# A change to a kernel

A Trainium2 kernel in raw Bass. Each change is traced through the code before it is run; then its result is given, and at the end why.

## The inputs

The reference program's inputs, by name, type and shape:

~~~text
x: float32 [3125, 128]
src: int32 [103125]
dst: int32 [103125]
edge_type_32: int32 [103125]
edge_weight1: float32 [103125, 1]
L0_gnn_W: float32 [128, 128]
L0_gnn_att_src: float32 [8, 16]
L0_gnn_att_dst: float32 [8, 16]
L0_gnn_bias: float32 [128]
L1_gnn_weight: float32 [8, 128, 128]
L1_gnn_w_comp: float32 [32, 8]
L1_gnn_loop_weight: float32 [128, 128]
L1_gnn_h_bias: float32 [128]
~~~

## The kernel

This version passes the check below.

~~~python
from contextlib import ExitStack
import concourse.bass as bass
from concourse import mybir
P = 128
N, E, D, H, C, R, B = 3125, 103125, 128, 8, 16, 32, 8
TILE = 128
G = 8
NG = -(-E // (TILE * G)) // 2 * 2 + 1
T = NG * G
TT = T + 2 * G
NI = (NG - 1) // 2
W0, S0 = 32, 4
W1, S1 = 16, 2
NB = -(-N // P)
NP = NB * P
CB = 5
NC = NB // CB
CW = CB * P
ROW0 = D + H
HW = D + 2 * H
SPREAD = 60.0
EPS = 1e-5
SLOPE = 0.2
VS = 15
M2 = 32 + H
def build(nc, x, src_t, dst_t, typ_t, wgt_t, w_att, att_src, att_dst, bias0, basis,
          w_comp, w_loop, bias1, out):
    f32, i32 = mybir.dt.float32, mybir.dt.int32
    ALU, ACT, AX = mybir.AluOpType, mybir.ActivationFunctionType, mybir.AxisListType
    ctx = ExitStack()
    with ctx:
        def sb(name, shape, dt=f32):
            return ctx.enter_context(nc.sbuf_tensor(name, shape, dt))
        def sem(name):
            return ctx.enter_context(nc.semaphore(name))
        table0 = nc.dram_tensor("table0", (NP, ROW0), f32, kind="Internal").ap()
        table1 = nc.dram_tensor("table1", (NP, D), f32, kind="Internal").ap()
        coef_row = nc.dram_tensor("coef_row", (TILE, B), f32, kind="Internal").ap()
        src_i = sb("src_i", [P, TT], i32)
        dst_f = sb("dst_f", [P, TT])
        loc0 = sb("loc0", [P, TT])
        loc1 = sb("loc1", [P, TT])
        typ_f = sb("typ_f", [P, TT])
        wgt = sb("wgt", [P, TT])
        xs = sb("xs", [P, NB * D])
        h1T = sb("h1T", [P, NP])
        hwT = sb("hwT", [P, NP])
        big = sb("big", [P, B * NP])
        agg1 = big[:, :].rearrange("p (b n) -> p b n", b=B)
        aggT = big[:, 0:NP]
        denT = big[:, NP:2 * NP]
        winT = big[:, 2 * NP:3 * NP]
        dscT = big[:, 3 * NP:4 * NP]
        sscT = big[:, 4 * NP:5 * NP]
        maxT = big[:, 5 * NP:6 * NP]
        hw = big[:, 6 * NP:6 * NP + NB * HW].rearrange("p (b f) -> p b f", b=NB)
        ones = sb("ones", [P, P])
        ident = sb("ident", [P, P])
        iota_i = sb("iota_i", [P, W0], i32)
        iota = sb("iota", [P, W0])
        quad = sb("quad", [P, 4])
        head_of = sb("head_of", [P, H])
        head_to = sb("head_to", [H, P])
        pick = sb("pick", [M2, 2 * H])
        w_sb = sb("w_sb", [P, D])
        wT = sb("wT", [P, D])
        att_c = sb("att_c", [P, 2])
        att_m = sb("att_m", [P, 2 * H])
        wcat = sb("wcat", [P, HW])
        w_dd = sb("w_dd", [P, M2])
        w_ss = sb("w_ss", [P, M2])
        comp4 = sb("comp4", [P, B])
        comp_bd = sb("comp_bd", [P, 4, B])
        basis_sb = sb("basis_sb", [P, B, D])
        loop_sb = sb("loop_sb", [P, D])
        bias0_b = sb("bias0_b", [P, D])
        bias1_b = sb("bias1_b", [P, D])
        eps_t = sb("eps_t", [P, 1])
        smax = sb("smax", [M2, 1])
        smin = sb("smin", [M2, 1])
        bad = sb("bad", [P, 4])
        mark = sb("mark", [P, 5])
        flag_f = sb("flag_f", [1, 1])
        flag = sb("flag", [1, 1], i32)
        msum = sb("msum", [P, CB])
        vsum = sb("vsum", [P, CB])
        rinv = sb("rinv", [P, CB])
        rstd = sb("rstd", [P, CB])
        work = sb("work", [P, 2 * G * ROW0 + G * D + 2 * G * D])
        g0 = work[:, 0:2 * G * ROW0].rearrange("p (s t f) -> p s t f", s=2, t=G)
        msg = work[:, 2 * G * ROW0:2 * G * ROW0 + G * D].rearrange("p (t f) -> p t f", t=G)
        g1 = work[:, 0:2 * G * D].rearrange("p (s t f) -> p s t f", s=2, t=G)
        sel1 = work[:, 2 * G * ROW0:2 * G * ROW0 + 2 * G * D].rearrange("p (s t b w) -> p s t b w", s=2, t=G, b=B)
        LNW = CW
        xm = work[:, 0:LNW]
        hc = work[:, LNW:2 * LNW]
        hcT = work[:, 2 * LNW:3 * LNW]
        sq = work[:, 3 * LNW:4 * LNW]
        tmp = work[:, 4 * LNW:5 * LNW]
        stg = work[:, 5 * LNW:6 * LNW]
        xm3, hc3, hcT3, sq3, tmp3 = (v.rearrange("p (b f) -> p b f", b=CB) for v in (xm, hc, hcT, sq, tmp))
        basei = big[:, 5 * NP:5 * NP + TT].bitcast(i32)
        dst_i = big[:, 5 * NP + TT:5 * NP + 2 * TT].bitcast(i32)
        typ_i = big[:, 5 * NP + 2 * TT:5 * NP + 3 * TT].bitcast(i32)
        chk = big[:, 6 * NP + NB * HW:6 * NP + NB * HW + TT]
        gz, gm, gp = xm[0:H, 0:TILE], sq[0:H, 0:TILE], tmp[0:H, 0:TILE]
        gcb = msg.rearrange("p t f -> p (t f)")
        aggc = work[:, 0:2 * B * P].rearrange("p (s b n) -> p s b n", s=2, b=B)
        h1c = work[:, 2 * B * P:2 * B * P + 2 * P].rearrange("p (s n) -> p s n", s=2)
        outc = work[:, 2 * B * P + 2 * P:2 * B * P + 4 * P].rearrange("p (s n) -> p s n", s=2)
        first = sb("first", [1, TT], i32)
        idx = sb("idx", [P, 2, G], i32)
        oh = sb("oh", [P, 2, G, W0])
        ohT = sb("ohT", [P, 2, P])
        awin = sb("awin", [M2, 2, 4, W0])
        bdw = sb("bdw", [P, 2, 4, 2 * H])
        zt = sb("zt", [P, G, H])
        lt = sb("lt", [P, G, H])
        pt = sb("pt", [P, 2, G, H])
        oh1 = sb("oh1", [P, G, W1])
        coef = sb("coef", [P, G, B])
        dstg = sb("dstg", [H, CW])
        mstg = sb("mstg", [M2, CW])
        pself = sb("pself", [P, CB, H])
        zself = sb("zself", [P, CB, H])
        rself = sb("rself", [P, CB, H])
        ps = ctx.enter_context(nc.psum_tensor("ps", [P, 8 * 512], f32))
        def at(start, size):
            return slice(start, start + size) if isinstance(start, int) else bass.ds(start, size)
        def bank(k, cols, off=0):
            return ps[:, k * 512 + off:k * 512 + off + cols]
        s_const = sem("s_const")
        s_edges = sem("s_edges")
        s_x = sem("s_x")
        s_src = sem("s_src")
        s_gset = sem("s_gset")
        s_vset = sem("s_vset")
        s_pset = sem("s_pset")
        s_flag = sem("s_flag")
        s_hc = sem("s_hc")
        s_sqrt = sem("s_sqrt")
        s_var = sem("s_var")
        s_hcp = sem("s_hcp")
        s_hcT = sem("s_hcT")
        s_prj = sem("s_prj")
        s_prjc = sem("s_prjc")
        s_sc = sem("s_sc")
        s_scc = sem("s_scc")
        s_prT = sem("s_prT")
        s_prTc = sem("s_prTc")
        s_tab0 = sem("s_tab0")
        s_prep = sem("s_prep")
        got0 = [sem("got0_a"), sem("got0_b")]
        got1 = [sem("got1_a"), sem("got1_b")]
        s_idx = sem("s_idx")
        s_oh = sem("s_oh")
        s_ohp = sem("s_ohp")
        s_ohT = sem("s_ohT")
        s_awin = sem("s_awin")
        s_winp = sem("s_winp")
        s_bdw = sem("s_bdw")
        s_ade = sem("s_ade")
        s_log = sem("s_log")
        s_p = sem("s_p")
        s_msg = sem("s_msg")
        s_agg = sem("s_agg")
        s_v0 = sem("s_v0")
        s_a0 = sem("s_a0")
        s_l0 = sem("s_l0")
        s_idx1 = sem("s_idx1")
        s_oe = sem("s_oe")
        s_oep = sem("s_oep")
        s_oeT = sem("s_oeT")
        s_cop = sem("s_cop")
        s_sel = sem("s_sel")
        s_agg1 = sem("s_agg1")
        s_a1 = sem("s_a1")
        s_v1 = sem("s_v1")
        s_l1 = sem("s_l1")
        s_mst = sem("s_mst")
        s_mtp = sem("s_mtp")
        s_mlog = sem("s_mlog")
        s_mp = sem("s_mp")
        s_vm = sem("s_vm")
        s_vs = sem("s_vs")
        s_h1p = sem("s_h1p")
        s_h1T = sem("s_h1T")
        s_tab1 = sem("s_tab1")
        s_zero = sem("s_zero")
        s_fst = sem("s_fst")
        s_fp = sem("s_fp")
        s_fo = sem("s_fo")
        s_out = [sem("s_out_a"), sem("s_out_b")]
        s_gv = sem("s_gv")
        s_gz = sem("s_gz")
        s_gp = sem("s_gp")
        s_gb = sem("s_gb")
        s_gc = sem("s_gc")
        s_gw = sem("s_gw")
        s_gr = sem("s_gr")
        s_gu = sem("s_gu")
        block = ctx.enter_context(nc.Block())
        def groups(eng, step):
            step(0, 0, 1)
            with eng.Fori(0, NI) as i:
                step(i * 2 + 1, 1, i + 1)
                step(i * 2 + 2, 0, i + 2)
        CONST_DMAS = 11
        EDGE_DMAS = 5
        @block.sync
        def _(sp):
            sp.dma_start(xs[:, :].rearrange("p (b f) -> p b f", b=NB),
                         x.rearrange("(b p) f -> p b f", p=P)).then_inc(s_x, 16)
            sp.dma_start(w_sb[:], w_att).then_inc(s_const, 16)
            sp.dma_start(att_c[:, 0:1], att_src.rearrange("h (c o) -> (h c) o", o=1)).then_inc(s_const, 16)
            sp.dma_start(att_c[:, 1:2], att_dst.rearrange("h (c o) -> (h c) o", o=1)).then_inc(s_const, 16)
            sp.dma_start(src_i[:], src_t).then_inc(s_src, 16)
            sp.dma_start(dst_i, dst_t).then_inc(s_edges, 16)
            sp.dma_start(basei, dst_t[0, :].partition_broadcast(P)).then_inc(s_edges, 16)
            sp.dma_start(first[:], dst_t[0:1, :]).then_inc(s_edges, 16)
            sp.dma_start(typ_i, typ_t).then_inc(s_edges, 16)
            sp.dma_start(wgt[:], wgt_t).then_inc(s_edges, 16)
            for q in range(4):
                sp.dma_start(comp4[32 * q:32 * q + R, :], w_comp).then_inc(s_const, 16)
            sp.dma_start(basis_sb[:], basis.rearrange("b d f -> d b f")).then_inc(s_const, 16)
            sp.dma_start(loop_sb[:], w_loop).then_inc(s_const, 16)
            sp.dma_start(bias0_b[:], bias0.partition_broadcast(P)).then_inc(s_const, 16)
            sp.dma_start(bias1_b[:], bias1.partition_broadcast(P)).then_inc(s_const, 16)
            with sp.Fori(0, NC) as c:
                sp.wait_ge(s_prjc, c + 1)
                sp.dma_start(table0[bass.ds(c * CW, CW), :].rearrange("(b p) f -> p b f", p=P),
                             hw[:, bass.ds(c * CB, CB), 0:ROW0]).then_inc(s_tab0, 16)
            with sp.Fori(0, NC) as c:
                sp.wait_ge(s_hc, c + NC + 1)
                sp.dma_start(table1[bass.ds(c * CW, CW), :].rearrange("(b p) f -> p b f", p=P),
                             hc.rearrange("p (b f) -> p b f", b=CB)).then_inc(s_tab1, 16)
            sp.wait_ge(s_flag, 1)
            general = sp.value_load(flag[0:1, 0:1], min_val=0, max_val=1)
            with sp.If(general > 0):
                with sp.Fori(0, T) as t:
                    sp.wait_ge(s_gc, t + 1)
                    sp.dma_start(coef_row, coef[:, 0, :]).then_inc(s_gw, 16)
                    sp.wait_ge(s_gw, t * 16 + 16)
                    sp.dma_start(msg.rearrange("p t f -> p (t f)"),
                                 coef_row.rearrange("(o e) b -> o (e b)", o=1)[0].partition_broadcast(P)
                                 ).then_inc(s_gr, 16)
            def store(n, s):
                sp.wait_ge(s_fo, n + 3)
                sp.dma_start(out[bass.ds(n * P, P), :] if not isinstance(n, int) else out[n * P:n * P + P, :],
                             outc[:, s, :]).then_inc(s_out[s], 16)
            with sp.Fori(0, NB // 2) as i:
                store(i * 2, 0)
                store(i * 2 + 1, 1)
            store(NB - 1, 0)
            sp.wait_ge(s_out[0], 16 * (NB // 2 + 1))
            sp.wait_ge(s_out[1], 16 * (NB // 2))
        @block.gpsimd
        def _(pool):
            nc.gpsimd.iota(iota_i[:], pattern=[[1, W0]], base=0, channel_multiplier=0).then_inc(s_gset, 1)
            nc.gpsimd.memset(ones[:], 1.0).then_inc(s_gset, 1)
            pool.wait_ge(s_gset, 2)
            nc.gpsimd.affine_select(out=ident[:], in_=ones[:], pattern=[[-1, P]], base=0, channel_multiplier=1,
                                    compare_op=ALU.is_equal, fill=0.0).then_inc(s_gset, 1)
            nc.gpsimd.affine_select(out=quad[:], in_=ones[:, 0:4], pattern=[[-32, 4]], base=0,
                                    channel_multiplier=1, compare_op=ALU.is_ge, fill=0.0).then_inc(s_gset, 1)
            nc.gpsimd.affine_select(out=head_of[:], in_=ones[:, 0:H], pattern=[[-C, H]], base=0,
                                    channel_multiplier=1, compare_op=ALU.is_ge, fill=0.0).then_inc(s_gset, 1)
            nc.gpsimd.affine_select(out=head_to[:], in_=ones[0:H, :], pattern=[[1, P]], base=0,
                                    channel_multiplier=-C, compare_op=ALU.is_ge, fill=0.0).then_inc(s_gset, 1)
            nc.gpsimd.affine_select(out=pick[:, 0:H], in_=ones[0:M2, 0:H], pattern=[[-1, H]], base=0,
                                    channel_multiplier=1, compare_op=ALU.is_equal, fill=0.0).then_inc(s_gset, 1)
            nc.gpsimd.affine_select(out=pick[:, H:2 * H], in_=ones[0:M2, 0:H], pattern=[[-1, H]], base=-32,
                                    channel_multiplier=1, compare_op=ALU.is_equal, fill=0.0).then_inc(s_gset, 1)
            pool.wait_ge(s_gset, 8)
            nc.gpsimd.affine_select(out=quad[:], in_=quad[:], pattern=[[32, 4]], base=31,
                                    channel_multiplier=-1, compare_op=ALU.is_ge, fill=0.0).then_inc(s_gset, 1)
            nc.gpsimd.affine_select(out=head_of[:], in_=head_of[:], pattern=[[C, H]], base=C - 1,
                                    channel_multiplier=-1, compare_op=ALU.is_ge, fill=0.0).then_inc(s_gset, 1)
            nc.gpsimd.affine_select(out=head_to[:], in_=head_to[:], pattern=[[-1, P]], base=C - 1,
                                    channel_multiplier=C, compare_op=ALU.is_ge, fill=0.0).then_inc(s_gset, 1)
            nc.gpsimd.memset(aggT, 0.0).then_inc(s_gset, 1)
            nc.gpsimd.memset(denT[0:H], 0.0).then_inc(s_gset, 1)
            nc.gpsimd.memset(winT[0:M2], 0.0).then_inc(s_gset, 1)
            pool.wait_ge(s_flag, 1)
            general = pool.value_load(flag[0:1, 0:1], min_val=0, max_val=1)
            def gathers(table, g, got, staged):
                def step(gi, s, nth):
                    pool.wait_ge(staged, gi + 1)
                    pool.nop(nofuse=True)
                    for t in range(G):
                        nc.gpsimd.indirect_dma_start(
                            out=g[:, s, t, :], out_offset=None, in_=table,
                            in_offset=bass.IndirectOffsetOnAxis(ap=idx[:, s, t:t + 1], axis=0),
                        ).then_inc(got[s], 16)
                groups(pool, step)
            pool.wait_ge(s_tab0, 16 * NC)
            with pool.If(general < 1):
                gathers(table0, g0, got0, s_idx)
            pool.wait_ge(s_tab1, 16 * NC)
            with pool.If(general < 1):
                gathers(table1, g1, got1, s_idx1)
        @block.scalar
        def _(act):
            with act.Fori(0, NC) as c:
                act.wait_ge(s_var, c + 1)
                nc.scalar.activation(rstd[:], vsum[:], ACT.Sqrt, bias=eps_t[:], scale=1.0 / D).then_inc(s_sqrt, 1)
                act.wait_ge(s_hcp, c + 1)
                nc.scalar.copy(hcT, bank(0, CW)).then_inc(s_hcT, 1)
                act.wait_ge(s_prj, c + 1)
                nc.scalar.copy(hw[:, bass.ds(c * CB, CB), :],
                               ps[:, 1024:1024 + CB * 256].rearrange("p (b f) -> p b f", b=CB)[:, :, 0:HW]
                               ).then_inc(s_prjc, 1)
                act.wait_ge(s_prT, c + 1)
                nc.scalar.copy(hwT[:, bass.ds(c * CW, CW)], bank(5, CW)).then_inc(s_prTc, 1)
            act.wait_ge(s_src, 16)
            act.wait_ge(s_flag, 1)
            general = act.value_load(flag[0:1, 0:1], min_val=0, max_val=1)
            def stage(gi, s, staged):
                nc.scalar.copy(idx[:, s, :], src_i[:, at(gi * G, G)]).then_inc(staged, 1)
            def windows(gi):
                for k in range(2):
                    n0 = act.value_load(first[0:1, at(gi * G + k * S0, 1)], min_val=0, max_val=N)
                    last = nc.scalar.copy(awin[:, k, :, :],
                                          winT[0:M2, bass.ds(n0, W0)].unsqueeze(1).to_broadcast([M2, 4, W0]))
                last.then_inc(s_awin, 1)
            def transposed(gi, ready, done):
                act.wait_ge(ready, gi + 1)
                nc.scalar.copy(ohT[:].rearrange("p s e -> p (s e)"), bank(0, 2 * P)).then_inc(done, 1)
            def attention(gi, s, nth):
                act.wait_ge(s_ade, gi + 1)
                windows(gi + 1)
                act.wait_ge(s_log, gi + 1)
                nc.scalar.activation(pt[:, s], zt[:], ACT.Exp).then_inc(s_p, 1)
                transposed(gi + 1, s_ohp, s_ohT)
                act.wait_ge(s_msg, gi + 1)
                stage(gi + 2, s, s_idx)
            with act.If(general < 1):
                stage(0, 0, s_idx)
                stage(1, 1, s_idx)
                act.wait_ge(s_prep, 1)
                windows(0)
                transposed(0, s_ohp, s_ohT)
                groups(act, attention)
            with act.If(general > 0):
                with act.Fori(0, T) as t:
                    act.wait_ge(s_gz, t + 1)
                    nc.scalar.activation(gp, gz, ACT.Exp).then_inc(s_gp, 1)
            act.wait_ge(s_l0, 1)
            with act.Fori(0, NC) as c:
                act.wait_ge(s_vm, c * 9 + 1)
                nc.scalar.copy(stg, aggT[:, bass.ds(c * CW, CW)]).then_inc(s_mst, 1)
                nc.scalar.copy(dstg[:], denT[0:H, bass.ds(c * CW, CW)]).then_inc(s_mst, 1)
                nc.scalar.copy(mstg[32:M2, :], winT[32:M2, bass.ds(c * CW, CW)]).then_inc(s_mst, 1)
                act.wait_ge(s_mlog, c + 1)
                nc.scalar.activation(pself[:], zself[:], ACT.Exp).then_inc(s_mp, 1)
                act.wait_ge(s_var, c + NC + 1)
                nc.scalar.activation(rstd[:], vsum[:], ACT.Sqrt, bias=eps_t[:], scale=1.0 / D).then_inc(s_sqrt, 1)
                act.wait_ge(s_h1p, c + 1)
                nc.scalar.copy(h1T[:, bass.ds(c * CW, CW)], bank(0, CW)).then_inc(s_h1T, 1)
            def relational(gi, s, nth):
                transposed(gi + 1, s_oep, s_oeT)
                act.wait_ge(s_agg1, gi + 1)
                stage(gi + 2, s, s_idx1)
            with act.If(general < 1):
                stage(0, 0, s_idx1)
                stage(1, 1, s_idx1)
                transposed(0, s_oep, s_oeT)
                groups(act, relational)
            act.wait_ge(s_l1, 1)
            def stage_block(n, s):
                act.wait_ge(s_fp, n + 1)
                nc.scalar.copy(aggc[:, s], agg1[:, :, bass.ds(n * P, P)] if not isinstance(n, int)
                               else agg1[:, :, n * P:n * P + P]).then_inc(s_fst, 1)
                nc.scalar.copy(h1c[:, s], h1T[:, bass.ds(n * P, P)] if not isinstance(n, int)
                               else h1T[:, n * P:n * P + P]).then_inc(s_fst, 1)
            with act.Fori(0, NB // 2) as i:
                stage_block(i * 2, 0)
                stage_block(i * 2 + 1, 1)
            stage_block(NB - 1, 0)
        @block.vector
        def _(dve):
            def layernorm(c, chunk):
                xv = xs[:, bass.ds(c * CW, CW)].rearrange("p (b f) -> p b f", b=CB)
                base = chunk * 4
                nc.vector.tensor_reduce(out=msum[:], in_=xv, axis=AX.X, op=ALU.add).then_inc(s_vs, 1)
                dve.wait_ge(s_vs, base + 1)
                nc.vector.scalar_tensor_tensor(out=xm3, in0=msum[:].unsqueeze(2).to_broadcast([P, CB, D]),
                                               scalar=-1.0 / D, in1=xv, op0=ALU.mult, op1=ALU.add).then_inc(s_vs, 1)
                dve.wait_ge(s_vs, base + 2)
                nc.vector.tensor_tensor(out=sq3, in0=xm3, in1=xm3, op=ALU.mult).then_inc(s_vs, 1)
                dve.wait_ge(s_vs, base + 3)
                nc.vector.tensor_reduce(out=vsum[:], in_=sq3, axis=AX.X, op=ALU.add).then_inc(s_var, 1)
                dve.wait_ge(s_sqrt, chunk + 1)
                nc.vector.reciprocal(rinv[:], rstd[:]).then_inc(s_vs, 1)
                dve.wait_ge(s_vs, base + 4)
                nc.vector.scalar_tensor_tensor(out=hc3, in0=xm3, scalar=0.0,
                                               in1=rinv[:].unsqueeze(2).to_broadcast([P, CB, D]),
                                               op0=ALU.max, op1=ALU.mult).then_inc(s_hc, 1)
            nc.vector.memset(eps_t[:], EPS).then_inc(s_vset, 1)
            nc.vector.memset(w_dd[:], 0.0).then_inc(s_vset, 1)
            nc.vector.memset(w_ss[:], 0.0).then_inc(s_vset, 1)
            nc.vector.memset(bad[:], 0.0).then_inc(s_vset, 1)
            dve.wait_ge(s_gset, 14)
            dve.wait_ge(s_const, 16 * CONST_DMAS)
            nc.vector.tensor_copy(iota[:], iota_i[:]).then_inc(s_vset, 1)
            for k in range(2):
                nc.vector.tensor_tensor(out=att_m[:, k * H:k * H + H], in0=head_of[:],
                                        in1=att_c[:, k:k + 1].to_broadcast([P, H]), op=ALU.mult).then_inc(s_vset, 1)
            nc.vector.tensor_tensor(out=comp_bd[:], in0=quad[:].unsqueeze(2).to_broadcast([P, 4, B]),
                                    in1=comp4[:].unsqueeze(1).to_broadcast([P, 4, B]), op=ALU.mult).then_inc(s_vset, 1)
            nc.vector.tensor_copy(wcat[:, 0:D], w_sb[:]).then_inc(s_vset, 1)
            dve.wait_ge(s_pset, 1)
            nc.vector.tensor_copy(wT[:], bank(0, P)).then_inc(s_vset, 1)
            dve.wait_ge(s_pset, 2)
            nc.vector.tensor_copy(wcat[:, D:HW], bank(1, 2 * H)).then_inc(s_vset, 1)
            for k in (0, 32):
                nc.vector.tensor_copy(w_ss[:, k:k + H], bank(1, H)).then_inc(s_vset, 1)
                nc.vector.tensor_copy(w_dd[:, k:k + H], bank(1, H, H)).then_inc(s_vset, 1)
            dve.wait_ge(s_edges, 16 * EDGE_DMAS)
            nc.vector.tensor_copy(dst_f[:], dst_i).then_inc(s_vset, 1)
            nc.vector.tensor_copy(typ_f[:], typ_i).then_inc(s_vset, 1)
            for loc, sh in ((loc0, S0), (loc1, S1)):
                nc.vector.tensor_tensor(
                    out=loc[:].rearrange("p (k j) -> p k j", j=sh), in0=dst_i.rearrange("p (k j) -> p k j", j=sh),
                    in1=basei.rearrange("p (k j) -> p k j", j=sh)[:, :, 0:1].to_broadcast([P, TT // sh, sh]),
                    op=ALU.subtract).then_inc(s_vset, 1)
            dve.wait_ge(s_vset, VS + 4)
            nc.vector.tensor_scalar(out=chk, in0=loc0[:], scalar1=0.0, scalar2=None, op0=ALU.is_lt).then_inc(s_vset, 1)
            for n, (loc, lim, op) in enumerate(((loc0, W0 - 1.0, ALU.is_gt), (loc1, 0.0, ALU.is_lt),
                                                (loc1, W1 - 1.0, ALU.is_gt))):
                dve.wait_ge(s_vset, VS + 5 + n)
                nc.vector.scalar_tensor_tensor(out=chk, in0=loc[:], scalar=lim, in1=chk, op0=op,
                                               op1=ALU.add).then_inc(s_vset, 1)
            dve.wait_ge(s_vset, VS + 8)
            nc.vector.scalar_tensor_tensor(out=chk, in0=dst_f[:], scalar=float(N), in1=chk, op0=ALU.is_lt,
                                           op1=ALU.mult).then_inc(s_vset, 1)
            dve.wait_ge(s_vset, VS + 9)
            nc.vector.tensor_reduce(out=bad[:, 0:1], in_=chk, axis=AX.X, op=ALU.max).then_inc(s_vset, 1)
            dve.wait_ge(s_x, 16)
            with dve.Fori(0, NC) as c:
                layernorm(c, c)
                dve.wait_ge(s_sc, c + 1)
                nc.vector.tensor_copy(dscT[0:M2, bass.ds(c * CW, CW)], bank(5, CW)[0:M2])
                nc.vector.tensor_copy(sscT[0:M2, bass.ds(c * CW, CW)], bank(0, CW)[0:M2]).then_inc(s_scc, 1)
            dve.wait_ge(s_scc, NC)
            nc.vector.tensor_reduce(out=smax[:], in_=sscT[0:M2, 0:N], axis=AX.X, op=ALU.max).then_inc(s_vset, 1)
            nc.vector.tensor_reduce(out=smin[:], in_=sscT[0:M2, 0:N], axis=AX.X, op=ALU.min).then_inc(s_vset, 1)
            dve.wait_ge(s_vset, VS + 12)
            nc.vector.tensor_scalar(out=bad[0:H, 1:2], in0=smax[0:H], scalar1=smin[0:H], scalar2=SPREAD,
                                    op0=ALU.subtract, op1=ALU.is_gt).then_inc(s_vset, 1)
            dve.wait_ge(s_pset, 3)
            nc.vector.tensor_reduce(out=flag_f[:], in_=bank(7, 2)[0:1], axis=AX.X, op=ALU.add).then_inc(s_vset, 1)
            dve.wait_ge(s_vset, VS + 14)
            nc.vector.tensor_scalar(out=flag[:], in0=flag_f[:], scalar1=0.0, scalar2=None,
                                    op0=ALU.is_gt).then_inc(s_flag, 1)
            dve.wait_ge(s_flag, 1)
            general = dve.value_load(flag[0:1, 0:1], min_val=0, max_val=1)
            with dve.If(general < 1):
                nc.vector.tensor_scalar(out=maxT[0:M2, :], in0=dscT[0:M2, :], scalar1=smax[:], scalar2=None,
                                        op0=ALU.add).then_inc(s_vset, 1)
            with dve.If(general > 0):
                nc.vector.tensor_copy(maxT[0:M2, :], sscT[0:M2, :]).then_inc(s_gv, 1)
                dve.wait_ge(s_gv, 1)
                dve.sem_clear(s_gv)
                with dve.Fori(0, T) as t:
                    with dve.Fori(0, TILE) as e:
                        u = dve.value_load(src_t[bass.ds(e, 1), bass.ds(t, 1)], min_val=0, max_val=N - 1)
                        v = dve.value_load(dst_t[bass.ds(e, 1), bass.ds(t, 1)], min_val=0, max_val=N)
                        nc.vector.tensor_tensor(out=maxT[0:M2, bass.ds(v, 1)], in0=maxT[0:M2, bass.ds(v, 1)],
                                                in1=sscT[0:M2, bass.ds(u, 1)], op=ALU.max).then_inc(s_gv, 1)
                        dve.wait_ge(s_gv, e + 1)
                        dve.nop(nofuse=True)
                    dve.sem_clear(s_gv)
                nc.vector.tensor_tensor(out=maxT[0:M2, :], in0=maxT[0:M2, :], in1=dscT[0:M2, :],
                                        op=ALU.add).then_inc(s_vset, 1)
            dve.wait_ge(s_vset, VS + 15)
            nc.vector.tensor_copy(winT[0:H, :], dscT[0:H, :])
            nc.vector.scalar_tensor_tensor(out=winT[32:M2, :], in0=maxT[32:M2, :], scalar=SLOPE, in1=maxT[32:M2, :],
                                           op0=ALU.mult, op1=ALU.max).then_inc(s_prep, 1)
            def one_hot0(gi, s):
                nc.vector.tensor_tensor(
                    out=oh[:, s], in0=loc0[:, at(gi * G, G)].unsqueeze(2).to_broadcast([P, G, W0]),
                    in1=iota[:].unsqueeze(1).to_broadcast([P, G, W0]), op=ALU.is_equal).then_inc(s_oh, 1)
            def spread0(gi):
                dve.wait_ge(s_winp, gi + 1)
                nc.vector.tensor_tensor(
                    out=bdw[:], in0=bank(1, 4 * H).rearrange("p (k h) -> p k h", k=2).unsqueeze(2)
                    .to_broadcast([P, 2, 4, 2 * H]),
                    in1=quad[:].unsqueeze(1).unsqueeze(3).to_broadcast([P, 2, 4, 2 * H]),
                    op=ALU.mult).then_inc(s_bdw, 1)
            def add0(gi, s):
                n0 = [dve.value_load(first[0:1, at(gi * G + k * S0, 1)], min_val=0, max_val=N) for k in range(2)]
                dve.wait_ge(s_agg, gi + 1)
                for k in range(2):
                    if k:
                        dve.wait_ge(s_a0, gi * 4 + 2)
                    for table, part in ((aggT[:, bass.ds(n0[k], W0)], bank(3 + s, W0, k * W0)),
                                        (denT[0:H, bass.ds(n0[k], W0)], bank(5 + s, W0, k * W0)[0:H])):
                        nc.vector.tensor_tensor(out=table, in0=table, in1=part, op=ALU.add).then_inc(s_a0, 1)
            def attention(gi, s, nth):
                ade = bank(2, 2 * 4 * 2 * H).rearrange("p (t h) -> p t h", t=G)
                dve.wait_ge(got0[s], nth * (16 * G))
                dve.wait_ge(s_ade, gi + 1)
                nc.vector.tensor_tensor(out=zt[:], in0=g0[:, s, :, D:ROW0], in1=ade[:, :, 0:H],
                                        op=ALU.add).then_inc(s_v0, 1)
                dve.wait_ge(s_v0, gi * 3 + 1)
                nc.vector.scalar_tensor_tensor(out=lt[:], in0=zt[:], scalar=SLOPE, in1=zt[:], op0=ALU.mult,
                                               op1=ALU.max).then_inc(s_v0, 1)
                dve.wait_ge(s_v0, gi * 3 + 2)
                nc.vector.tensor_tensor(out=lt[:], in0=lt[:], in1=ade[:, :, H:2 * H],
                                        op=ALU.subtract).then_inc(s_v0, 1)
                dve.wait_ge(s_v0, gi * 3 + 3)
                nc.vector.tensor_scalar(out=zt[:], in0=lt[:], scalar1=0.0, scalar2=None,
                                        op0=ALU.min).then_inc(s_log, 1)
                one_hot0(gi + 1, 1 - s)
                if not isinstance(gi, int):
                    add0(gi - 1, 1 - s)
                dve.wait_ge(s_p, gi + 1)
                nc.vector.tensor_tensor(
                    out=msg.rearrange("p t (h c) -> p t h c", h=H),
                    in0=g0[:, s, :, 0:D].rearrange("p t (h c) -> p t h c", h=H),
                    in1=pt[:, s].unsqueeze(3).to_broadcast([P, G, H, C]), op=ALU.mult).then_inc(s_msg, 1)
                spread0(gi + 1)
            with dve.If(general < 1):
                one_hot0(0, 0)
                spread0(0)
                groups(dve, attention)
                add0(NG - 1, 0)
                dve.wait_ge(s_a0, 4 * NG)
            with dve.If(general > 0):
                dve.wait_ge(s_prep, 1)
                nc.vector.scalar_tensor_tensor(out=maxT[0:M2, :], in0=maxT[0:M2, :], scalar=SLOPE,
                                               in1=maxT[0:M2, :], op0=ALU.mult, op1=ALU.max).then_inc(s_gv, 1)
                dve.wait_ge(s_gv, 1)
                dve.sem_clear(s_gv)
                with dve.Fori(0, T) as t:
                    with dve.Fori(0, TILE) as e:
                        u = dve.value_load(src_t[bass.ds(e, 1), bass.ds(t, 1)], min_val=0, max_val=N - 1)
                        v = dve.value_load(dst_t[bass.ds(e, 1), bass.ds(t, 1)], min_val=0, max_val=N)
                        nc.vector.tensor_tensor(out=gz[:, bass.ds(e, 1)], in0=sscT[0:H, bass.ds(u, 1)],
                                                in1=dscT[0:H, bass.ds(v, 1)], op=ALU.add)
                        nc.vector.tensor_copy(gm[:, bass.ds(e, 1)], maxT[0:H, bass.ds(v, 1)]).then_inc(s_gv, 1)
                    dve.wait_ge(s_gv, TILE)
                    nc.vector.scalar_tensor_tensor(out=gz, in0=gz, scalar=SLOPE, in1=gz, op0=ALU.mult,
                                                   op1=ALU.max).then_inc(s_gv, 1)
                    dve.wait_ge(s_gv, TILE + 1)
                    nc.vector.tensor_tensor(out=gz, in0=gz, in1=gm, op=ALU.subtract).then_inc(s_gz, 1)
                    dve.wait_ge(s_gb, t + 1)
                    dve.nop(nofuse=True)
                    dve.sem_clear(s_gv)
                    with dve.Fori(0, TILE) as e:
                        u = dve.value_load(src_t[bass.ds(e, 1), bass.ds(t, 1)], min_val=0, max_val=N - 1)
                        v = dve.value_load(dst_t[bass.ds(e, 1), bass.ds(t, 1)], min_val=0, max_val=N)
                        nc.vector.tensor_tensor(out=denT[0:H, bass.ds(v, 1)], in0=denT[0:H, bass.ds(v, 1)],
                                                in1=gp[:, bass.ds(e, 1)], op=ALU.add)
                        nc.vector.scalar_tensor_tensor(
                            out=aggT[:, bass.ds(v, 1)], in0=hwT[:, bass.ds(u, 1)], scalar=ps[:, bass.ds(e, 1)],
                            in1=aggT[:, bass.ds(v, 1)], op0=ALU.mult, op1=ALU.add).then_inc(s_gv, 1)
                        dve.wait_ge(s_gv, e + 1)
                        dve.nop(nofuse=True)
                    dve.sem_clear(s_gv)
            nc.vector.memset(mark[:, 0:1], 0.0).then_inc(s_l0, 1)
            nc.vector.memset(mark[:, 1:2], 0.0).then_inc(s_vm, 1)
            with dve.Fori(0, NC) as c:
                hwc = hw[:, bass.ds(c * CB, CB), :]
                xv = xs[:, bass.ds(c * CW, CW)].rearrange("p (b f) -> p b f", b=CB)
                shf = bank(2, CB * H).rearrange("p (b h) -> p b h", b=CB)
                den = bank(3, CB * H).rearrange("p (b h) -> p b h", b=CB)
                num = bank(4, CW).rearrange("p (b f) -> p b f", b=CB)
                base = c * 9 + 1
                nc.vector.tensor_tensor(out=zself[:], in0=hwc[:, :, D:ROW0], in1=hwc[:, :, ROW0:HW],
                                        op=ALU.add).then_inc(s_vm, 1)
                dve.wait_ge(s_vm, base + 1)
                nc.vector.scalar_tensor_tensor(out=rself[:], in0=zself[:], scalar=SLOPE, in1=zself[:], op0=ALU.mult,
                                               op1=ALU.max).then_inc(s_vm, 1)
                dve.wait_ge(s_vm, base + 2)
                dve.wait_ge(s_mtp, c + 1)
                nc.vector.tensor_tensor(out=zself[:], in0=rself[:], in1=shf, op=ALU.subtract).then_inc(s_mlog, 1)
                dve.wait_ge(s_mp, c + 1)
                nc.vector.tensor_tensor(out=rself[:], in0=pself[:], in1=den, op=ALU.add).then_inc(s_vm, 1)
                nc.vector.tensor_tensor(out=tmp3.rearrange("p b (h c) -> p b h c", h=H),
                                        in0=hwc[:, :, 0:D].rearrange("p b (h c) -> p b h c", h=H),
                                        in1=pself[:].unsqueeze(3).to_broadcast([P, CB, H, C]),
                                        op=ALU.mult).then_inc(s_vm, 1)
                dve.wait_ge(s_vm, base + 4)
                nc.vector.reciprocal(zself[:], rself[:]).then_inc(s_vm, 1)
                nc.vector.tensor_tensor(out=tmp3, in0=tmp3, in1=num, op=ALU.add).then_inc(s_vm, 1)
                dve.wait_ge(s_vm, base + 6)
                nc.vector.tensor_tensor(out=tmp3.rearrange("p b (h c) -> p b h c", h=H),
                                        in0=tmp3.rearrange("p b (h c) -> p b h c", h=H),
                                        in1=zself[:].unsqueeze(3).to_broadcast([P, CB, H, C]),
                                        op=ALU.mult).then_inc(s_vm, 1)
                nc.vector.tensor_tensor(out=xv, in0=xv, in1=bias0_b[:].unsqueeze(1).to_broadcast([P, CB, D]),
                                        op=ALU.add).then_inc(s_vm, 1)
                dve.wait_ge(s_vm, base + 8)
                nc.vector.tensor_tensor(out=xv, in0=xv, in1=tmp3, op=ALU.add).then_inc(s_vm, 1)
                dve.wait_ge(s_vm, base + 9)
                dve.nop(nofuse=True)
                layernorm(c, c + NC)
                dve.wait_ge(s_h1p, c + 1)
                dve.wait_ge(s_tab1, c * 16 + 16)
            nc.vector.memset(big[:], 0.0).then_inc(s_zero, 1)
            dve.wait_ge(s_zero, 1)
            def select1(gi, s):
                nc.vector.tensor_tensor(
                    out=oh[:, 0], in0=typ_f[:, at(gi * G, G)].unsqueeze(2).to_broadcast([P, G, R]),
                    in1=iota[:].unsqueeze(1).to_broadcast([P, G, R]), op=ALU.is_equal).then_inc(s_oe, 1)
                if not (isinstance(gi, int) and gi == 0):
                    dve.wait_ge(s_sel, gi)
                nc.vector.tensor_tensor(
                    out=oh1[:], in0=loc1[:, at(gi * G, G)].unsqueeze(2).to_broadcast([P, G, W1]),
                    in1=iota[:, 0:W1].unsqueeze(1).to_broadcast([P, G, W1]), op=ALU.is_equal).then_inc(s_v1, 1)
                dve.wait_ge(s_cop, gi + 1)
                nc.vector.tensor_tensor(
                    out=coef[:], in0=bank(1, G * B).rearrange("p (t b) -> p t b", t=G),
                    in1=wgt[:, at(gi * G, G)].unsqueeze(2).to_broadcast([P, G, B]), op=ALU.mult).then_inc(s_v1, 1)
                dve.wait_ge(s_v1, gi * 2 + 2)
                nc.vector.tensor_tensor(
                    out=sel1[:, s], in0=oh1[:].unsqueeze(2).to_broadcast([P, G, B, W1]),
                    in1=coef[:].unsqueeze(3).to_broadcast([P, G, B, W1]), op=ALU.mult).then_inc(s_sel, 1)
            def relational(gi, s, nth):
                select1(gi + 1, 1 - s)
                n0 = [dve.value_load(first[0:1, at(gi * G + k * S1, 1)], min_val=0, max_val=N)
                      for k in range(G // S1)]
                dve.wait_ge(s_agg1, gi + 1)
                for k in range(G // S1):
                    if k or not isinstance(gi, int):
                        dve.wait_ge(s_a1, gi * 4 + k)
                    table = agg1[:, :, bass.ds(n0[k], W1)]
                    nc.vector.tensor_tensor(
                        out=table, in0=table,
                        in1=bank(2 + s, B * W1, k * B * W1).rearrange("p (b w) -> p b w", b=B),
                        op=ALU.add).then_inc(s_a1, 1)
            with dve.If(general < 1):
                select1(0, 0)
                groups(dve, relational)
                dve.wait_ge(s_a1, 4 * NG)
            with dve.If(general > 0):
                with dve.Fori(0, T) as t:
                    nc.vector.tensor_tensor(out=oh[:, 0, 0, :], in0=typ_f[:, bass.ds(t, 1)].to_broadcast([P, R]),
                                            in1=iota[:], op=ALU.is_equal).then_inc(s_oe, 1)
                    dve.wait_ge(s_oep, t + 1)
                    nc.vector.tensor_copy(ohT[0:R, 0, :], bank(0, P)[0:R]).then_inc(s_oeT, 1)
                    dve.wait_ge(s_cop, t + 1)
                    nc.vector.tensor_tensor(out=coef[:, 0, :], in0=bank(1, B),
                                            in1=wgt[:, bass.ds(t, 1)].to_broadcast([P, B]),
                                            op=ALU.mult).then_inc(s_gc, 1)
                    dve.wait_ge(s_gr, t * 16 + 16)
                    dve.nop(nofuse=True)
                    with dve.Fori(0, TILE) as e:
                        u = dve.value_load(src_t[bass.ds(e, 1), bass.ds(t, 1)], min_val=0, max_val=N - 1)
                        v = dve.value_load(dst_t[bass.ds(e, 1), bass.ds(t, 1)], min_val=0, max_val=N)
                        nc.vector.scalar_tensor_tensor(
                            out=agg1[:, :, bass.ds(v, 1)].rearrange("p b o -> p (b o)"), in0=gcb[:, bass.ds(e * B, B)],
                            scalar=h1T[:, bass.ds(u, 1)],
                            in1=agg1[:, :, bass.ds(v, 1)].rearrange("p b o -> p (b o)"), op0=ALU.mult,
                            op1=ALU.add).then_inc(s_gv, 1)
                        dve.wait_ge(s_gv, e + 1)
                        dve.nop(nofuse=True)
                    dve.sem_clear(s_gv)
            nc.vector.memset(mark[:, 2:3], 0.0).then_inc(s_l1, 1)
            for k in range(2):
                nc.vector.memset(mark[:, 3 + k:4 + k], 0.0).then_inc(s_fo, 1)
            def finish(n, s, stores):
                dve.wait_ge(s_fp, n + 3)
                if stores is not None:
                    dve.wait_ge(s_out[s], stores)
                at = bass.ds(n * P, P) if not isinstance(n, int) else slice(n * P, n * P + P)
                nc.vector.scalar_tensor_tensor(out=outc[:, s, :], in0=bank(3 + s, D), scalar=0.0, in1=xs[:, at],
                                               op0=ALU.max, op1=ALU.add).then_inc(s_fo, 1)
            finish(0, 0, None)
            finish(1, 1, None)
            with dve.Fori(1, NB // 2) as i:
                finish(i * 2, 0, i * 16)
                finish(i * 2 + 1, 1, i * 16)
            finish(NB - 1, 0, NB // 2 * 16)
        @block.tensor
        def _(pe):
            mm, tr = nc.tensor.matmul, nc.tensor.transpose
            def cols(at, n, rows=P):
                return ps[0:rows, at:at + n]
            def blocks(src, at):
                for k in range(CB):
                    last = tr(cols(at + k * P, P), src[:, k * P:k * P + P], ident[:])
                return last
            def wide(at, w, rows):
                mm(cols(at, 512, rows), w, hcT[:, 0:512], start=True, stop=True)
                return mm(cols(at + 512, CW - 512, rows), w, hcT[:, 512:CW], start=True, stop=True)
            pe.wait_ge(s_const, 16 * CONST_DMAS)
            pe.wait_ge(s_gset, 3)
            tr(cols(0, P), w_sb[:], ident[:]).then_inc(s_pset, 1)
            pe.wait_ge(s_vset, 10)
            mm(cols(512, 2 * H), wT[:], att_m[:], start=True, stop=True).then_inc(s_pset, 1)
            pe.wait_ge(s_vset, VS)
            with pe.Fori(0, NC) as c:
                pe.wait_ge(s_hc, c + 1)
                blocks(hc, 0).then_inc(s_hcp, 1)
                pe.wait_ge(s_hcT, c + 1)
                for k in range(CB):
                    last = mm(cols(1024 + k * 256, HW), hcT[:, k * P:k * P + P], wcat[:], start=True, stop=True)
                last.then_inc(s_prj, 1)
                wide(5 * 512, w_dd[:], M2)
                wide(0, w_ss[:], M2).then_inc(s_sc, 1)
                pe.wait_ge(s_scc, c + 1)
                wide(5 * 512, w_sb[:], P).then_inc(s_prT, 1)
            pe.wait_ge(s_vset, VS + 13)
            mm(cols(7 * 512, 2, 1), ones[:, 0:1], bad[:, 0:2], start=True, stop=True).then_inc(s_pset, 1)
            pe.wait_ge(s_flag, 1)
            general = pe.value_load(flag[0:1, 0:1], min_val=0, max_val=1)
            def turn(gi, s, ready, done):
                pe.wait_ge(ready, gi + 1)
                for k in range(2):
                    last = tr(cols(k * P, P), oh[:, s, k * 4:k * 4 + 4, :].rearrange("p t w -> p (t w)"), ident[:])
                last.then_inc(done, 1)
            def window0(gi):
                pe.wait_ge(s_awin, gi + 1)
                for k in range(2):
                    last = mm(cols(512 + k * 2 * H, 2 * H), awin[:, k].rearrange("p q w -> p (q w)"), pick[:],
                              start=True, stop=True)
                last.then_inc(s_winp, 1)
            def scores0(gi):
                pe.wait_ge(s_ohT, gi + 1)
                pe.wait_ge(s_bdw, gi + 1)
                for k in range(2):
                    last = mm(cols(1024 + k * 8 * H, 8 * H), ohT[:, k, :], bdw[:, k].rearrange("p q h -> p (q h)"),
                              start=True, stop=True)
                last.then_inc(s_ade, 1)
            def attention(gi, s, nth):
                turn(gi + 1, 1 - s, s_oh, s_ohp)
                window0(gi + 1)
                pe.wait_ge(s_msg, gi + 1)
                for k in range(2):
                    for j in range(S0):
                        t = k * S0 + j
                        mm(cols((3 + s) * 512 + k * W0, W0), msg[:, t, :], oh[:, s, t, :], start=(j == 0),
                           stop=(j == S0 - 1))
                    for j in range(S0):
                        t = k * S0 + j
                        last = mm(cols((5 + s) * 512 + k * W0, W0, H), pt[:, s, t, :], oh[:, s, t, :],
                                  start=(j == 0), stop=(j == S0 - 1))
                last.then_inc(s_agg, 1)
                scores0(gi + 1)
            with pe.If(general < 1):
                turn(0, 0, s_oh, s_ohp)
                window0(0)
                scores0(0)
                groups(pe, attention)
            with pe.If(general > 0):
                with pe.Fori(0, T) as t:
                    pe.wait_ge(s_gp, t + 1)
                    mm(cols(0, TILE), head_to[:], gp, start=True, stop=True).then_inc(s_gb, 1)
            with pe.Fori(0, NC) as c:
                pe.wait_ge(s_mst, c * 3 + 3)
                blocks(stg, 4 * 512)
                for k in range(CB):
                    at = slice(k * P, k * P + P)
                    tr(cols(3 * 512 + k * H, H), dstg[:, at], ident[0:H, 0:H])
                    last = tr(cols(2 * 512 + k * H, H), mstg[32:M2, at], ident[32:M2, 32:M2])
                last.then_inc(s_mtp, 1)
                pe.wait_ge(s_hc, c + NC + 1)
                blocks(hc, 0).then_inc(s_h1p, 1)
            pe.wait_ge(s_h1T, NC)
            def coefs1(gi):
                turn(gi, 0, s_oe, s_oep)
                pe.wait_ge(s_oeT, gi + 1)
                for k in range(2):
                    last = mm(cols(512 + k * 4 * B, 4 * B), ohT[:, k, :], comp_bd[:].rearrange("p q b -> p (q b)"),
                              start=True, stop=True)
                last.then_inc(s_cop, 1)
            def relational(gi, s, nth):
                coefs1(gi + 1)
                pe.wait_ge(s_sel, gi + 1)
                pe.wait_ge(got1[s], nth * (16 * G))
                for t in range(G):
                    last = mm(cols((2 + s) * 512 + t // S1 * B * W1, B * W1), g1[:, s, t, :],
                              sel1[:, s, t].rearrange("p b w -> p (b w)"), start=(t % S1 == 0),
                              stop=(t % S1 == S1 - 1))
                last.then_inc(s_agg1, 1)
            with pe.If(general < 1):
                coefs1(0)
                groups(pe, relational)
            with pe.If(general > 0):
                with pe.Fori(0, T) as t:
                    pe.wait_ge(s_oe, t + 1)
                    tr(cols(0, P, R), oh[:, 0, 0, :], ident[:]).then_inc(s_oep, 1)
                    pe.wait_ge(s_oeT, t + 1)
                    mm(cols(512, B), ohT[0:R, 0, :], comp4[0:R, :], start=True, stop=True).then_inc(s_cop, 1)
            for _ in range(2):
                pe.sem_inc(s_fp, 1)
            def product(n, s):
                pe.wait_ge(s_fst, n * 2 + 2)
                pe.wait_ge(s_fo, n + 1)
                for b in range(B):
                    mm(cols((3 + s) * 512, D), aggc[:, s, b, :], basis_sb[:, b, :], start=(b == 0), stop=False)
                mm(cols((3 + s) * 512, D), h1c[:, s, :], loop_sb[:], start=False, stop=False)
                mm(cols((3 + s) * 512, D), ones[0:1, :], bias1_b[0:1, :], start=False, stop=True).then_inc(s_fp, 1)
            with pe.Fori(0, NB // 2) as i:
                product(i * 2, 0)
                product(i * 2 + 1, 1)
            product(NB - 1, 0)
def kernel(x, src, dst, edge_type_32, edge_weight1, L0_gnn_W, L0_gnn_att_src, L0_gnn_att_dst, L0_gnn_bias,
           L1_gnn_weight, L1_gnn_w_comp, L1_gnn_loop_weight, L1_gnn_h_bias):
    import numpy as np
    import concourse.bacc as bacc
    from concourse.bass_utils import run_bass_kernel_spmd
    def tiles(a, pad, n):
        full = np.full(n * TILE, pad, a.dtype)
        full[:E] = a.reshape(-1)
        return np.ascontiguousarray(full.reshape(n, TILE).T)
    xp = np.zeros((NP, D), x.dtype)
    xp[:N] = x
    arrays = {
        "x_pad": xp, "src_t": tiles(src, 0, TT), "dst_t": tiles(dst, N, TT),
        "typ_t": tiles(edge_type_32, 0, TT), "wgt_t": tiles(edge_weight1, 0, TT), "w_att": L0_gnn_W,
        "att_src": L0_gnn_att_src, "att_dst": L0_gnn_att_dst, "bias0": L0_gnn_bias, "basis": L1_gnn_weight,
        "w_comp": L1_gnn_w_comp, "w_loop": L1_gnn_loop_weight, "bias1": L1_gnn_h_bias,
    }
    nc = bacc.Bacc("TRN2", target_bir_lowering=False, num_devices=1)
    arrays = {k: np.ascontiguousarray(v) for k, v in arrays.items()}
    args = [nc.dram_tensor(k, v.shape, mybir.dt.from_np(v.dtype), kind="ExternalInput").ap()
            for k, v in arrays.items()]
    out = nc.dram_tensor("out", (NP, D), mybir.dt.float32, kind="ExternalOutput").ap()
    build(nc, *args, out)
    res = run_bass_kernel_spmd(nc, [arrays], core_ids=[0])
    return res.results[0]["out"][:N]
~~~

## The check

Each version is built for the chip and then run in the instruction-level simulator with its race detector on. The run must end, and the outputs must be finite and agree with the reference within bounds. A version can fail by a data race, a semaphore race, a deadlock, NaN or inf, wrong values, a read of memory that it has not written, or a refusal by the build. The simulator fills memory that was never written with NaN and refuses most reads of bytes that still belong to an earlier tile.

## Change 1, to the kernel above

~~~diff
--- before.py
+++ after.py
@@ -79,7 +79,7 @@
         smax = sb("smax", [M2, 1])
         smin = sb("smin", [M2, 1])
         bad = sb("bad", [P, 4])
-        mark = sb("mark", [P, 5])
+        mark = sb("mark", [P, 6])
         flag_f = sb("flag_f", [1, 1])
         flag = sb("flag", [1, 1], i32)
         msum = sb("msum", [P, CB])
@@ -327,10 +327,9 @@
                 act.wait_ge(ready, gi + 1)
                 nc.scalar.copy(ohT[:].rearrange("p s e -> p (s e)"), bank(0, 2 * P)).then_inc(done, 1)
             def attention(gi, s, nth):
-                act.wait_ge(s_ade, gi + 1)
-                windows(gi + 1)
                 act.wait_ge(s_log, gi + 1)
                 nc.scalar.activation(pt[:, s], zt[:], ACT.Exp).then_inc(s_p, 1)
+                windows(gi + 1)
                 transposed(gi + 1, s_ohp, s_ohT)
                 act.wait_ge(s_msg, gi + 1)
                 stage(gi + 2, s, s_idx)
@@ -492,8 +491,7 @@
                 n0 = [dve.value_load(first[0:1, at(gi * G + k * S0, 1)], min_val=0, max_val=N) for k in range(2)]
                 dve.wait_ge(s_agg, gi + 1)
                 for k in range(2):
-                    if k:
-                        dve.wait_ge(s_a0, gi * 4 + 2)
+                    dve.wait_ge(s_a0, gi * 4 + 2 * k + 1)
                     for table, part in ((aggT[:, bass.ds(n0[k], W0)], bank(3 + s, W0, k * W0)),
                                         (denT[0:H, bass.ds(n0[k], W0)], bank(5 + s, W0, k * W0)[0:H])):
                         nc.vector.tensor_tensor(out=table, in0=table, in1=part, op=ALU.add).then_inc(s_a0, 1)
@@ -513,20 +511,21 @@
                 nc.vector.tensor_scalar(out=zt[:], in0=lt[:], scalar1=0.0, scalar2=None,
                                         op0=ALU.min).then_inc(s_log, 1)
                 one_hot0(gi + 1, 1 - s)
-                if not isinstance(gi, int):
-                    add0(gi - 1, 1 - s)
                 dve.wait_ge(s_p, gi + 1)
                 nc.vector.tensor_tensor(
                     out=msg.rearrange("p t (h c) -> p t h c", h=H),
                     in0=g0[:, s, :, 0:D].rearrange("p t (h c) -> p t h c", h=H),
                     in1=pt[:, s].unsqueeze(3).to_broadcast([P, G, H, C]), op=ALU.mult).then_inc(s_msg, 1)
                 spread0(gi + 1)
+                if not isinstance(gi, int):
+                    add0(gi - 1, 1 - s)
             with dve.If(general < 1):
+                nc.vector.memset(mark[:, 5:6], 0.0).then_inc(s_a0, 1)
                 one_hot0(0, 0)
                 spread0(0)
                 groups(dve, attention)
                 add0(NG - 1, 0)
-                dve.wait_ge(s_a0, 4 * NG)
+                dve.wait_ge(s_a0, 4 * NG + 1)
             with dve.If(general > 0):
                 dve.wait_ge(s_prep, 1)
                 nc.vector.scalar_tensor_tensor(out=maxT[0:M2, :], in0=maxT[0:M2, :], scalar=SLOPE,
~~~

### Trace

1. The diff, in order:
 - `mark` grows from 5 to 6 columns.
 - Scalar `attention` drops `wait_ge(s_ade, gi + 1)` and issues `windows(gi + 1)` after the Exp. This touches `awin`, `winT`, `first`, `s_awin`.
 - `add0` waits `s_a0` at `gi * 4 + 2 * k + 1` for both k. This touches `aggT`, `denT`, banks 3 to 6.
 - Vector `attention` moves `add0(gi - 1, 1 - s)` from before the `msg` write to after `spread0(gi + 1)`.
 - A memset of `mark[:, 5:6]` increments `s_a0`, and the final wait becomes `4 * NG + 1`.

2. `mark[:, 5:6]`: column 5 is inside the new shape, no line reads it, and the later memsets use columns 0 to 4. It is 4 bytes more per partition, a legal vector memset into SBUF.

3. `s_a0` counts. NG = 101 (103125/1024 rounds up to 101, made odd). The memset gives 1; each `add0` gives 4.
 - `add0(0)`: waits 1, then 1 + 2 = 3.
 - `add0(50)`: 1 + 200 = 201 before it; waits 201 and 203.
 - `add0(100)`: waits 401 and 403; the end wait is 405 = 1 + 404.
 Every wait equals the number of earlier increments, all from the vector queue, so no later increment can stand in. Overlapping `aggT` windows of adjacent groups are ordered by the k = 0 wait. That matters at the tail, where `add0(99, 1)` is directly followed by `add0(100, 0)`.

4. Is `awin` overwritten while the tensor engine still reads it? `windows(gi + 1)` now follows `act.wait_ge(s_log, gi + 1)`. The vector engine reaches that increment only after `dve.wait_ge(s_ade, gi + 1)`. `s_ade` comes from `scores0(gi)`, issued after `window0(gi)`; the Trainium skill's TensorE page states that matmuls complete in program order. In addition `spread0(gi)` waited `s_winp >= gi + 1` before that `s_log`. The removed wait is implied.

5. `ohT` had the same removed wait in front of it: `transposed(gi + 1)` overwrites what `scores0(gi)` read. It still follows `s_log`, hence `s_ade >= gi + 1`. Closed.

6. `msg` is a single buffer, and `add0(gi - 1)` with its `wait_ge(s_agg, ...)` used to precede the write of `msg` for gi. Does anything still hold that write until the matmuls of gi - 1 have read `msg`? Take gi = 1. The vector engine starts with `dve.wait_ge(s_ade, 2)`. That increment is on `scores0(1)`, which the tensor queue issues in `attention(0)` after the `last.then_inc(s_agg, 1)` matmuls of group 0. By in-order matmul completion, `s_ade` = 2 means that `msg`, `pt` and `oh` of group 0 have been read. For gi = 2, `s_ade >= 3` covers group 1; for gi = 100, `s_ade >= 101` covers group 99. The write is safe without the `s_agg` wait.

7. Accumulator banks now stay unread longer. For gi = 2 (s = 0), `add0(1, 1)` reads banks 4 and 6. Meanwhile the tensor engine may run group 2 into banks 3 and 5, then `scores0(3)` into bank 2: different banks. The next writer of 4 and 6 is group 3, behind `pe.wait_ge(s_msg, 4)`. The vector engine issues that `msg` after `add0(1)` and after waits such as `wait_ge(s_v0, 3 * 3 + 1)` on later vector instructions. ScalarE/VectorE queues are strict FIFO in the PSUM page, and these completion waits lie between. No overwrite and no bank collision.

8. `s_agg` may already be one ahead when `add0(gi - 1)` waits for gi. It only rises, from one engine in order, and group gi fills the other banks, so meeting the wait late is harmless.

9. Deadlock, loop trip gi = 1.
 - Vector gives `s_log` 2 and `s_oh` 3.
 - Scalar gives `s_p` 2, then `s_awin` 3.
 - Tensor does `turn(2)` on `s_oh` 3 and `window0(2)` on `s_awin` 3.
 - Scalar's `transposed(2)` needs only `turn(2)`.
 - Vector writes `msg` on `s_p` 2, and `spread0(2)` needs `s_winp` 3, given before the tensor's wait on `s_msg`.
 - `add0(0)` needs `s_agg` 1, already given before `s_ade` 2.
 No cycle. Trip 0 skips `add0`. In trip 100 `windows(101)` indexes `first` at 808 and 812, below TT = 824.

10. The exit: `add0(100, 0)` uses banks 3 and 5, matching even parity, waits `s_agg` 101, and the 405 wait precedes the `s_l0` increment that releases scalar reads of `aggT` and `denT`. Each group is added exactly once.

11. No fault was found. The riskiest access is the `msg` write no longer behind `s_agg`; `dve.wait_ge(s_ade, gi + 1)` closes it through tensor order. The forecast is a pass.

Verdict before the run: it passes the check (chance of passing: 93 in 100).

### Result

The version passed the check.

## Why change 1 passed

A near version failed with a data race:

~~~text
RaceCondition: Single-core race (core 0)
READ(big) without proper synchronization with prior op WRITE(big) which is DVE instruction #1181, but this READ is only synchronized with DVE instructions through #1180.
Prior Instruction I-1189 : DVE TensorTensor out=[dt.float32@big_set:R[DVE_tmp_1192][[25600, 128], [1, 32]]] in=[dt.float32@big_set:R[DVE_tmp_1192][[25600, 128], [1, 32]], dt.float32@ps_set+2080:[[4096, 128], [1, 32]]] op=AluOpType.add  update:S[s_a0]++1
[cut]
~~~

From that version to this one:

~~~diff
--- before.py
+++ after.py
@@ -80,5 +80,5 @@
         smin = sb("smin", [M2, 1])
         bad = sb("bad", [P, 4])
-        mark = sb("mark", [P, 5])
+        mark = sb("mark", [P, 6])
         flag_f = sb("flag_f", [1, 1])
         flag = sb("flag", [1, 1], i32)
@@ -492,6 +492,5 @@
                 dve.wait_ge(s_agg, gi + 1)
                 for k in range(2):
-                    if k:
-                        dve.wait_ge(s_a0, gi * 4 + 2)
+                    dve.wait_ge(s_a0, gi * 4 + 2 * k + 1)
                     for table, part in ((aggT[:, bass.ds(n0[k], W0)], bank(3 + s, W0, k * W0)),
                                         (denT[0:H, bass.ds(n0[k], W0)], bank(5 + s, W0, k * W0)[0:H])):
@@ -522,9 +521,10 @@
                     add0(gi - 1, 1 - s)
             with dve.If(general < 1):
+                nc.vector.memset(mark[:, 5:6], 0.0).then_inc(s_a0, 1)
                 one_hot0(0, 0)
                 spread0(0)
                 groups(dve, attention)
                 add0(NG - 1, 0)
-                dve.wait_ge(s_a0, 4 * NG)
+                dve.wait_ge(s_a0, 4 * NG + 1)
             with dve.If(general > 0):
                 dve.wait_ge(s_prep, 1)
~~~

The weak place is the tail. `groups` ends with `attention(100)`, whose last act is now `add0(99, 1)`; `add0(NG - 1, 0)` follows at once on the vector queue. Both read and rewrite `aggT` and `denT` windows inside `big`, which may overlap.

The near version already had the moved call, but waited on `s_a0` only `if k:`. In `add0(99, 1)` the wait of 99 * 4 + 2 = 398 covers its k = 0 pair and nothing later. The message fits: the prior write, I-1189, reads `ps` at 2080 = bank 4 + 32, the k = 1 `aggT` add, and the read is synchronized one DVE instruction short, #1180 against #1181. The reader is cut off; likely it is the k = 0 `aggT` add of `add0(NG - 1, 0)`.

Before the change, `add0(99, 1)` stood ahead of the `msg` write, so `wait_ge(s_agg, 101)`, which depends on `s_msg` 101, covered it. Moved behind `msg`, it lost that cover.

Here `dve.wait_ge(s_a0, gi * 4 + 2 * k + 1)` asks 401 at gi = 100, k = 0: the memset's 1 plus 400. The rule is on the Trainium skill's VectorE page, and the message agrees: program order on one engine does not make a read after a write safe.

On a chip. No chip run of this version is shown, and a pass in the simulator leaves that open.

The trace in hindsight. The forecast was right. Step 3 decided it: it named the tail, where `add0(99, 1)` is directly followed by `add0(100, 0)`, and gave the k = 0 wait as the orderer; the recount 1 + 4 * 100 = 401 holds. Step 11 called the `msg` write the riskiest access, while the near version broke at the pair from step 3; both were closed. No step rested on left-out lines. The pass agrees with the closures for `msg`, `awin`, `ohT` and the wait order.

To carry over. When a read-modify-write on one engine is moved past an instruction whose semaphore chain used to prove it complete, recheck the last trip against the code after the loop, and give the first access there its own completion wait.
